# A change to a kernel

A Trainium2 kernel in raw Bass. Each change is traced through the code before it is run; then its result is given, and at the end why.

## The inputs

From the reference program:

~~~python
kernel_name = 'mk_conv_seq_d1_conv_nchw32_8a6eb4'
~~~

The reference program's inputs, by name, type and shape:

~~~text
x: float32 [8, 32, 512, 512]
L0_conv_w_yl: float32 [32, 32, 42, 42]
L0_conv_w_yh: float32 [32, 32, 3, 42, 42]
~~~

## The kernel

This version passes the check below. Lines that stand in the diff are not repeated here, as marked.

~~~python
from contextlib import ExitStack
import numpy as np
import concourse.bass as bass
from concourse import mybir
from concourse.alu_op_type import AluOpType as ALU
F32 = mybir.dt.float32
P = 128
BATCH, CHANNELS, SIZE = 8, 32, 512
IMAGES = BATCH * CHANNELS
ROW_RUN = SIZE // P
SEGS = SIZE // P
BANDS, COEFS = 2, 42
ROWS = BANDS * COEFS
NEAR, STEP3, TILE = 25, 16, 32
SLOTS = 8
TURNS = IMAGES // SLOTS
TURNS_BATCH = CHANNELS // SLOTS
GROUP = 4
# ... lines 19 to 31 stand in the diff
               -0.031582039318031156, 0.0005538422009938016, 0.004777257511010651, -0.00107730108499558])
TAPS = len(LO)
HI = LO[::-1] * np.where(np.arange(TAPS) % 2, -1.0, 1.0)
LEVELS = 4
def analysis(n, taps):
    out = (n + TAPS - 1) // 2
    pad = (2 * (out - 1) - n + TAPS) // 2
    m = np.zeros((out, n))
    for r in range(out):
        for k in range(TAPS):
            c = 2 * r + k - pad
            c = -1 - c if c < 0 else c
            c = 2 * n - 1 - c if c >= n else c
            m[r, c] += taps[k]
    return m
def synthesis(n, taps):
    m = np.zeros((2 * n + 2 - TAPS, n))
    for s in range(m.shape[0]):
        for r in range(n):
            k = s + TAPS - 2 - 2 * r
            if 0 <= k < TAPS:
                m[s, r] = taps[k]
    return m
def low(levels):
    a, s, sizes = np.eye(SIZE), np.eye(SIZE), [SIZE]
    for _ in range(levels):
        a = analysis(sizes[-1], LO) @ a
        s = s @ synthesis(a.shape[0], LO)[:sizes[-1]]
        sizes.append(a.shape[0])
    return a, s, sizes[-1]
A3H, A4, A3W = 0, 128, 464
SW, SH, EYE, NEG = 592, 1104, 1616, 1744
CONSTS = NEG + 32
def constants():
    a, s, n = low(LEVELS - 1)
    last = np.concatenate([analysis(n, t) for t in (LO, HI)])
    back = np.concatenate([s @ synthesis(COEFS, t)[:n] for t in (LO, HI)], axis=1)
    c = np.zeros((P, CONSTS))
    for g in range(SEGS):
        part = slice(TILE * g, TILE * g + TILE)
        near = slice(STEP3 * g, STEP3 * g + NEAR)
        for r in range(ROW_RUN):
            at = A3H + TILE * r
            c[part, at:at + NEAR] = a[near, P * g + r:P * g + P:ROW_RUN].T
        for m in range(GROUP):
            turned = TILE * ((g + m) % SEGS)
            c[turned:turned + NEAR, A4 + ROWS * m:A4 + ROWS * (m + 1)] = last[:, near].T
        at = A3W + TILE * g
        c[:, at:at + NEAR] = a[near, P * g:P * g + P].T
    c[:ROWS, SW:SW + SIZE] = back.T
    for r in range(ROW_RUN):
        c[:ROWS, SH + P * r:SH + P * r + P] = back[r::ROW_RUN].T
# ... lines 84 to 92 stand in the diff
        def sb(name, shape):
            return ctx.enter_context(nc.sbuf_tensor(name, shape, F32))
        def sem(name):
            return ctx.enter_context(nc.semaphore(name))
        def sems(name, n):
# ... lines 98 to 128 stand in the diff
        x_loaded = sems("x_loaded", SLOTS)
        h_done = sems("h_done", HALVES)
        h_begun = sem("h_begun")
        h_copied = sem("h_copied")
        t_done = sem("t_done")
        t_copied = sem("t_copied")
        w_done = sem("w_done")
        w_copied = sem("w_copied")
        c_done = sem("c_done")
# ... lines 138 to 149 stand in the diff
        picked = sems("picked", 2)
        s_done = sems("s_done", 2)
        s_copied = sems("s_copied", 2)
        o_done = sems("o_done", 2)
        added = sems("added", 2)
        x_stored = sems("x_stored", SLOTS)
        early_loaded = sems("early_loaded", EARLY)
        early_stored = sem("early_stored")
# ... lines 158 to 166 stand in the diff
            for c in range(SLOTS):
                sp.dma_start(x_sb[:, c], x_rows[c]).then_inc(x_loaded[c], 16)
            with sp.Fori(1, TURNS) as t:
                for c in range(SLOTS):
# ... lines 171 to 206 stand in the diff
            def refill(c, t, first):
                sp.wait_ge(x_stored[c], 16 * (t - (c < EARLY)))
                sp.dma_start(x_sb[:, c], x_rows[first + c]).then_inc(x_loaded[c], 16)
            def after_first(c):
                if 2 <= c < 2 + EARLY:
                    refill(c - 2, 2, IMAGES - 3 * SLOTS)
                elif c >= 2:
                    refill(c - 2, 1, IMAGES - 2 * SLOTS)
            def after_second(c):
                if c < 2:
                    refill(c + SLOTS - 2, 1, IMAGES - 2 * SLOTS)
                elif c >= 2 + EARLY:
                    refill(c - 2, 2, IMAGES - 3 * SLOTS)
            for c in range(0, SLOTS, 2):
                store(c, 0, IMAGES - SLOTS)
                store(c + 1, 0, IMAGES - SLOTS)
                after_first(c)
                after_first(c + 1)
            for c in range(0, SLOTS, 2):
                for d in (c, c + 1):
                    if d < EARLY:
                        sp.wait_ge(added[1], SLOTS + d + 2)
                        sp.dma_start(out_rows[IMAGES - 2 * SLOTS + d], early[d]).then_inc(early_stored, 16)
                    else:
                        store(d, 1, IMAGES - 2 * SLOTS)
                after_second(c)
                after_second(c + 1)
            with sp.Fori(2, TURNS - 1) as t:
                first = t * -SLOTS + (IMAGES - SLOTS)
                after = t * -SLOTS + (IMAGES - 2 * SLOTS)
                for c in range(0, SLOTS, 2):
                    store(c, t, first)
                    store(c + 1, t, first)
                    for d in (c, c + 1):
                        if d < 2:
                            refill(d + SLOTS - 2, t, first)
                        else:
                            refill(d - 2, t + 1, after)
            for c in range(0, SLOTS, 2):
                store(c, TURNS - 1, 0)
                store(c + 1, TURNS - 1, 0)
                for d in (c, c + 1):
                    if d < 2:
                        refill(d + SLOTS - 2, TURNS - 1, 0)
            sp.wait_ge(early_stored, 16 * EARLY)
            for c in range(SLOTS):
                sp.wait_ge(x_stored[c], 16 * (TURNS - (c < EARLY)))
# ... lines 254 to 261 stand in the diff
                for m in range(GROUP):
                    pe.wait_ge(x_loaded[GROUP * a + m], 16 * (t + 1))
                pe.wait_ge(h_copied, GROUP * n)
                pe.sem_inc(h_begun, 1)
                for r in range(ROW_RUN):
                    for g in range(SEGS):
                        part = slice(TILE * g, TILE * g + TILE)
                        for m in range(GROUP):
                            to = TILE * ((g + m) % SEGS)
                            last = nc.tensor.matmul(ps[to:to + TILE, m], const[part, A3H + TILE * r:A3H + TILE * r + TILE],
                                                    x_sb[part, GROUP * a + m, r], start=r == 0, stop=r == ROW_RUN - 1)
                last.then_inc(h_done[a], 1)
            def turn_stage(a, t, m):
                n = GROUP * (HALVES * t + a) + m
                pe.wait_ge(h_copied, n + 1)
                if m >= 2:
                    pe.wait_ge(t_copied, n - 1)
                else:
                    pe.wait_ge(t_copied, GROUP * (HALVES * t + a))
                for k in range(SEGS):
                    last = nc.tensor.matmul(ps[:, 4 + m % 2, ROWS * k:ROWS * k + ROWS], along_h[:, m, P * k:P * k + P],
                                            const[:, A4 + ROWS * m:A4 + ROWS * (m + 1)], start=True, stop=True)
                last.then_inc(t_done, 1)
            def w_stage(n, after=None):
                pe.wait_ge(t_copied, GROUP * n + GROUP)
                if after is not None:
                    pe.wait_ge(m_copied, STEPS * after + STEPS)
                for k in range(SEGS):
                    at = A3W + TILE * k
                    last = nc.tensor.matmul(ps[TILE * k:TILE * k + TILE, 6, 0:GROUP * ROWS], const[:, at:at + TILE],
                                            turned[:, k].rearrange("p m r -> p (m r)"), start=True, stop=True)
                last.then_inc(w_done, 1)
            def last_stage(n):
                pe.wait_ge(w_copied, n + 1)
                pe.wait_ge(c_copied, n)
                nc.tensor.matmul(ps[0:ROWS, 7, 0:GROUP * ROWS], const[:, A4:A4 + ROWS], third,
                                 start=True, stop=True).then_inc(c_done, 1)
            def channels_stage(v, b):
                if v == 0:
                    pe.wait_ge(c_copied, CHANNELS // GROUP * (b + 1))
# ... lines 302 to 308 stand in the diff
                last.then_inc(m_done, 1)
            def turn1(t, first=False, batch=None):
                for a in range(HALVES):
                    n = HALVES * t + a
                    h_stage(a, t)
                    before = not first or a > 0
                    if before:
                        w_stage(n - 1, after=batch if a else None)
                    turn_stage(a, t, 0)
                    if before:
                        last_stage(n - 1)
                    for m in range(1, GROUP):
                        turn_stage(a, t, m)
                        if batch is not None and a == 0:
                            channels_stage(2 * m - 2, batch)
                            channels_stage(2 * m - 1, batch)
            turn1(0, first=True)
            with pe.Fori(1, TURNS_BATCH) as t:
                turn1(t)
            with pe.Fori(1, BATCH) as b:
                turn1(TURNS_BATCH * b, batch=b - 1)
                with pe.Fori(1, TURNS_BATCH) as r:
                    turn1(TURNS_BATCH * b + r)
            w_stage(HALVES * TURNS - 1)
# ... lines 333 to 367 stand in the diff
                                            start=True, stop=True, is_transpose=True)
                last.then_inc(d_done, 1)
            def spread_stage(c, t):
                p, n = c % 2, SLOTS // 2 * t + c // 2
                pe.wait_ge(picked[p], n + 1)
                pe.wait_ge(s_copied[p], n + 1)
                nc.tensor.matmul(ps[0:ROWS, p], pick[:, p], const[:, SW:SW + SIZE],
                                 start=True, stop=True).then_inc(s_done[p], 1)
            def out_stage(c, t):
                p, n = c % 2, SLOTS * t + c
                pe.wait_ge(s_copied[p], SLOTS // 2 * t + c // 2 + 2)
                for half in range(2):
                    pe.wait_ge(added[half], n + 1)
                    for k in (2 * half, 2 * half + 1):
                        last = nc.tensor.matmul(ps[:, 2 + k], const[:, SH + P * k:SH + P * k + P], spread[:, p],
                                                start=True, stop=True)
                    last.then_inc(o_done[half], 1)
            def turn2(t, last=False, batch=None):
                for c in range(SLOTS):
                    if c < SLOTS - 1:
                        spread_stage(c + 1, t)
                    elif not last:
                        spread_stage(0, t + 1)
                    out_stage(c, t)
# ... lines 392 to 400 stand in the diff
                    turn2(TURNS_BATCH * k + r)
                turn2(TURNS_BATCH * k + TURNS_BATCH - 1, batch=k + 1)
            with pe.Fori(TURNS - TURNS_BATCH, TURNS - 1) as t:
                turn2(t)
            turn2(TURNS - 1, last=True)
# ... lines 406 to 414 stand in the diff
            def copy_c(n):
                i = (GROUP * n) & (CHANNELS - GROUP)
                act.wait_ge(c_done, n + 1)
                nc.scalar.copy(coef[0:ROWS, :, bass.ds(i, GROUP)],
                               ps[0:ROWS, 7, 0:GROUP * ROWS].rearrange("p (m r) -> p r m", m=GROUP),
                               ).then_inc(c_copied, 1)
# ... lines 421 to 427 stand in the diff
                for a in range(HALVES):
                    for m in range(GROUP):
                        copy_h(a, t, m)
                    if not first or a > 0:
                        copy_c(HALVES * t + a - 1)
                    if batch is not None and a == 0:
                        for v in range(STEPS):
                            copy_m(v, batch)
            turn1(0, first=True)
            with act.Fori(1, TURNS_BATCH) as t:
                turn1(t)
            with act.Fori(1, BATCH) as b:
                turn1(TURNS_BATCH * b, batch=b - 1)
                with act.Fori(1, TURNS_BATCH) as r:
                    turn1(TURNS_BATCH * b + r)
# ... lines 443 to 490 stand in the diff
                p, n = c % 2, SLOTS // 2 * t + c // 2
                act.wait_ge(s_done[p], n + 1)
                act.wait_ge(o_done[1], SLOTS * t + c)
                nc.scalar.copy(spread[0:ROWS, p], ps[0:ROWS, p]).then_inc(s_copied[p], 1)
            def turn2(t, last=False, batch=None):
                for c in range(SLOTS):
                    if batch is not None and 2 <= c <= 4:
                        copy_delta(2 * (c - 2), batch)
                        copy_delta(2 * (c - 2) + 1, batch)
                    if c < SLOTS - 2:
# ... lines 501 to 507 stand in the diff
                    elif not last:
                        copy_spread(0, t + 1)
# ... lines 510 to 518 stand in the diff
            with act.Fori(0, BATCH - 1) as k:
                with act.Fori(0, TURNS_BATCH - 1) as r:
                    turn2(TURNS_BATCH * k + r)
                turn2(TURNS_BATCH * k + TURNS_BATCH - 1, batch=k + 1)
            with act.Fori(TURNS - TURNS_BATCH, TURNS - 1) as t:
                turn2(t)
            turn2(TURNS - 1, last=True)
        @block.vector
        def _(dve):
            for a in range(2):
                dve.sem_inc(added[a], 1)
            nc.vector.memset(diag[:], 0.0).then_inc(diag_cleared, 1)
            def copy_turned(a, t, m):
                dve.wait_ge(t_done, GROUP * (HALVES * t + a) + m + 1)
                nc.vector.tensor_copy(turned[:, :, m], ps[:, 4 + m % 2, 0:SEGS * ROWS].rearrange("p (k r) -> p k r", k=SEGS),
                                      ).then_inc(t_copied, 1)
            def copy_w(n):
                dve.wait_ge(w_done, n + 1)
                nc.vector.tensor_copy(third, ps[:, 6, 0:GROUP * ROWS]).then_inc(w_copied, 1)
            def turn1(t, first=False):
                for a in range(HALVES):
                    if not first or a > 0:
                        copy_w(HALVES * t + a - 1)
                    for m in range(GROUP):
                        copy_turned(a, t, m)
            turn1(0, first=True)
# ... lines 545 to 571 stand in the diff
                    part = rows[:, 2 * half:2 * half + 2]
                    nc.vector.tensor_tensor(part, ps[:, 2 + 2 * half:4 + 2 * half], part,
                                            ALU.add).then_inc(added[half], 1)
            for c in range(SLOTS):
                add(c, 0, x_sb[:, c])
            for c in range(SLOTS):
                if c < EARLY:
                    dve.wait_ge(early_loaded[c], 16)
                    add(c, 1, early[c])
                else:
                    dve.wait_ge(x_loaded[c], 16 * (TURNS + 1))
                    add(c, 1, x_sb[:, c])
            with dve.Fori(2, TURNS) as t:
                for c in range(SLOTS):
                    dve.wait_ge(x_loaded[c], 16 * (TURNS + t - (c < EARLY)))
                    add(c, t, x_sb[:, c])
def kernel(x, L0_conv_w_yl, L0_conv_w_yh):
    import concourse.bacc as bacc
    from concourse.bass_utils import run_bass_kernel_spmd
    w = np.concatenate([np.asarray(L0_conv_w_yl)[:, :, None], np.asarray(L0_conv_w_yh)], axis=2)
    w = w.reshape(CHANNELS, CHANNELS, BANDS, BANDS, COEFS, COEFS)
    w = w.transpose(0, 1, 3, 4, 2, 5).reshape(CHANNELS, CHANNELS, LINES, Q, PARTS, U)
# ... lines 594 to 601 stand in the diff
    out = nc.dram_tensor("out", (BATCH, CHANNELS, SIZE, SIZE), F32, kind="ExternalOutput").ap()
    wavelet_mix_kernel(nc, *args, out)
    r = run_bass_kernel_spmd(nc, [arrays], core_ids=[0])
    return r.results[0]["out"]
~~~

## The check

Each version is built for the chip and then run in the instruction-level simulator with its race detector on. The run must end, and the outputs must be finite and agree with the reference within bounds. A version can fail by a data race, a semaphore race, a deadlock, NaN or inf, wrong values, a read of memory that it has not written, or a refusal by the build. The simulator fills memory that was never written with NaN and refuses most reads of bytes that still belong to an earlier tile.

## Change 1, to the kernel above

~~~diff
--- before.py
+++ after.py
@@ -19,13 +19,15 @@
 HALVES = SLOTS // GROUP
 Q = 4
 LINES = ROWS // Q
-STEPS = -(-LINES // 4)
 FULL = LINES // 4
+STEPS = FULL + 1
 U = 14
 PARTS = ROWS // U
-WBUFS = 3
+GROUP3 = PARTS // 2
 QB = Q * BATCH
 W_CHUNK = U * 4 * CHANNELS
+REST = (U, U // 2)
+REST_BANK = 4
 EARLY = 6
 LO = np.array([0.11154074335008017, 0.4946238903983854, 0.7511339080215775, 0.3152503517092432,
                -0.22626469396516913, -0.12976686756709563, 0.09750160558707936, 0.02752286553001629,
@@ -84,9 +86,11 @@
     c[:, EYE:EYE + P] = np.eye(P)
     c[:, NEG:NEG + 32] = -np.tile(np.eye(32), (4, 1))
     return c.astype(np.float32)
-def lines(v):
-    return 4 if v < FULL else LINES - 4 * FULL
-def wavelet_mix_kernel(nc, x, w_full, w_rest, consts, out):
+def lines(s):
+    return 4 if s else 1
+def first_row(s):
+    return 4 * Q * (s - 1) if s else 4 * Q * FULL
+def wavelet_mix_kernel(nc, x, w_full, w_left_in, consts, out):
     x_rows = x.rearrange("b i (p r) w -> (b i) p r w", r=ROW_RUN)
     out_rows = out.rearrange("b i (p r) w -> (b i) p r w", r=ROW_RUN)
     with ExitStack() as ctx:
@@ -98,31 +102,51 @@
             return [sem(f"{name}{i}") for i in range(n)]
         const = sb("const", [P, CONSTS])
         x_sb = sb("x_sb", [P, SLOTS, ROW_RUN, SIZE])
-        mix_sb = sb("mix_sb", [P, STEPS, BATCH, 4, ROWS])
+        mix_sb = sb("mix_sb", [P, STEPS, 4, ROWS, BATCH])
         pick = sb("pick", [P, 2, ROWS])
-        spread = sb("spread", [P, 2, SIZE])
+        now = sb("now", [P, 4, GROUP3 * U, BATCH])
+        assert 4 * GROUP3 * U * BATCH >= 2 * SIZE
+        first_stage = const[:, 0:Q * ROWS]
+        assert Q * ROWS <= SW
+        spread = now[:].rearrange("p l u b -> p (l u b)")[:, 0:2 * SIZE].rearrange("p (a w) -> p a w", a=2)
         IMAGE = ROW_RUN * SIZE
-        work = sb("work", [P, EARLY * IMAGE])
-        along_h = work[:, 0:GROUP * SIZE].rearrange("p (m w) -> p m w", m=GROUP)
-        at = GROUP * SIZE
+        RING = 2 * IMAGE + CHANNELS * ROWS
+        DIAG = RING + PARTS * W_CHUNK
+        WORK = DIAG + 2 * 4 * U * QB
+        work = sb("work", [P, WORK])
+        along_h = work[:, 0:IMAGE].rearrange("p (m w) -> p m w", m=GROUP)
+        at = IMAGE
         turned = work[:, at:at + SEGS * GROUP * ROWS].rearrange("p (k m r) -> p k m r", k=SEGS, m=GROUP)
         at += SEGS * GROUP * ROWS
         third = work[:, at:at + GROUP * ROWS]
-        at += GROUP * ROWS
-        coef = work[:, at:at + CHANNELS * ROWS].rearrange("p (r i) -> p r i", i=CHANNELS)
-        used = at + CHANNELS * ROWS
-        free = (EARLY * IMAGE - used) // IMAGE
-        early = work[:, :].rearrange("p (a r w) -> p a r w", a=EARLY, r=ROW_RUN)
-        early = [early[:, (e - free) % EARLY] for e in range(EARLY)]
-        both = sb("both", [P, WBUFS * W_CHUNK + 2 * 4 * U * QB])
-        w_sb = both[:, 0:WBUFS * W_CHUNK].rearrange("p (a n) -> p a n", a=WBUFS)
-        at = WBUFS * W_CHUNK
-        diag = both[:, at:at + 2 * 4 * U * QB].rearrange(
-            "p (a l u n) -> p a l u n", a=2, l=4, u=U)
-        delta = both[:, 0:2 * CHANNELS * ROWS].rearrange("p (a r) -> p a r", r=ROWS)
-        assert 2 * CHANNELS * ROWS <= at
-        stage = both[:, at:at + STEPS * Q * ROWS].rearrange("p (v r) -> p v r", v=STEPS)
+        assert at + GROUP * ROWS <= 2 * IMAGE
+        coef = work[:, 2 * IMAGE:RING].rearrange("p (r i) -> p r i", i=CHANNELS)
+        w_sb = work[:, RING:DIAG].rearrange("p (a n) -> p a n", a=PARTS)
+        w_left = work[:, RING + 4 * W_CHUNK:RING + 4 * W_CHUNK + ROWS * CHANNELS].rearrange(
+            "p (r o) -> p r o", o=CHANNELS)
+        assert ROWS * CHANNELS <= 2 * W_CHUNK
+        diag = work[:, DIAG:WORK].rearrange("p (a l u n) -> p a l u n", a=2, l=4, u=U)
+        early = [0, IMAGE] + [RING + IMAGE * e for e in range(EARLY - 2)]
+        early = [work[:, e:e + IMAGE].rearrange("p (r w) -> p r w", r=ROW_RUN) for e in early]
+        APART = -(-(RING + IMAGE * (EARLY - 2) - 2 * IMAGE) // ROWS)
+        at = 2 * IMAGE + (APART + CHANNELS) * ROWS
+        delta = work[:, 2 * IMAGE:at].rearrange("p (a r) -> p a r", r=ROWS)
+        assert at + STEPS * Q * ROWS <= WORK
+        stage = work[:, at:at + STEPS * Q * ROWS].rearrange("p (v r) -> p v r", v=STEPS)
         ps = ctx.enter_context(nc.psum_tensor("ps", [P, 8, 512], F32))
+        def diag_of(j):
+            return diag[:, j % 2, :, 0:REST[j] if j < 2 else U]
+        def lines_of(j):
+            if j < 2:
+                at = 4 * REST[0] * j
+                return mix_sb[:, 0, 0, at:at + 4 * REST[j]].rearrange("p (l u) b -> p l u b", l=4)
+            v, c = divmod(j - 2, PARTS)
+            return mix_sb[:, v + 1, :, U * c:U * c + U]
+        def left_of(j, l):
+            u = REST[j]
+            at = 4 * REST[0] * j + u * l
+            of = ps[32 * l:32 * l + 32, REST_BANK + j, 0:u * QB].rearrange("p (u q b) -> p q u b", q=Q, b=BATCH)
+            return mix_sb[0:CHANNELS, 0, :, at:at + u], of
         const_loaded = sem("const_loaded")
         cleared = sem("cleared")
         diag_cleared = sem("diag_cleared")
@@ -138,12 +162,17 @@
         c_copied = sem("c_copied")
         m_done = sem("m_done")
         m_copied = sem("m_copied")
-        w_loaded = sems("w_loaded", WBUFS)
+        left_loaded = sem("left_loaded")
+        w_loaded = sems("w_loaded", PARTS)
+        neg_begun = sem("neg_begun")
+        now_copied = sem("now_copied")
+        first_staged = sem("first_staged")
+        neg_done = sem("neg_done")
         low_built = sems("low_built", 2)
         high_built = sems("high_built", 2)
         mixed = sems("mixed", 2)
-        mixed_copied = sems("mixed_copied", 2)
-        first_staged = sem("first_staged")
+        mixed_copied = sem("mixed_copied")
+        left_copied = sem("left_copied")
         staged = sem("staged")
         d_done = sem("d_done")
         d_copied = sem("d_copied")
@@ -158,9 +187,8 @@
         block = ctx.enter_context(nc.Block())
         @block.gpsimd
         def _(pool):
-            nc.gpsimd.memset(mix_sb[:, FULL], 0.0).then_inc(cleared, 1)
+            nc.gpsimd.memset(mix_sb[:, 0], 0.0).then_inc(cleared, 1)
             nc.gpsimd.memset(pick[:], 0.0).then_inc(cleared, 1)
-            nc.gpsimd.memset(spread[:], 0.0).then_inc(cleared, 1)
         @block.sync
         def _(sp):
             sp.dma_start(const[:], consts).then_inc(const_loaded, 16)
@@ -171,36 +199,28 @@
                     if c % GROUP == 0:
                         sp.wait_ge(h_done[c // GROUP], t)
                     sp.dma_start(x_sb[:, c], x_rows[SLOTS * t + c]).then_inc(x_loaded[c], 16)
-            def load_w(c, v, weights):
-                sp.dma_start(w_sb[:, c % WBUFS, 0:weights.shape[-1]], weights).then_inc(w_loaded[c % WBUFS], 16)
-            def weights_used(c, v):
-                sp.wait_ge(mixed[c % 2], PARTS // 2 * v + c // 2 + 2)
+            def load_w(p):
+                sp.dma_start(w_sb[:, p % PARTS], w_full[p]).then_inc(w_loaded[p % PARTS], 16)
+            def pieces_mixed(j):
+                sp.wait_ge(mixed[j % 2], j // 2 + 1)
             def load_early(e):
                 sp.dma_start(early[e], x_rows[IMAGES - 2 * SLOTS + e]).then_inc(early_loaded[e], 16)
-            for c in range(WBUFS):
-                load_w(c, 0, w_full[c])
-            for e in range(free):
+            sp.dma_start(w_left, w_left_in).then_inc(left_loaded, 16)
+            for p in range(4):
+                load_w(p)
+            sp.wait_ge(t_done, TURNS * SLOTS)
+            load_early(0)
+            sp.wait_ge(c_done, TURNS * HALVES)
+            load_early(1)
+            for p in range(4, PARTS * FULL):
+                if p < PARTS:
+                    pieces_mixed(1)
+                else:
+                    pieces_mixed(p - PARTS + 2)
+                load_w(p)
+            for e in range(2, EARLY):
+                pieces_mixed(PARTS * (FULL - 1) + e - 1 + 2)
                 load_early(e)
-            for c in range(WBUFS, PARTS):
-                weights_used(c - WBUFS, 0)
-                load_w(c, 0, w_full[c])
-                sp.wait_ge(m_done, STEPS * BATCH)
-                load_early(free + c - WBUFS)
-            with sp.Fori(1, FULL) as v:
-                for c in range(PARTS):
-                    if c < WBUFS:
-                        weights_used(c + PARTS - WBUFS, v - 1)
-                    else:
-                        weights_used(c - WBUFS, v)
-                    load_w(c, v, w_full[PARTS * v + c])
-            for e in range(free + WBUFS, EARLY):
-                load_early(e)
-            for c in range(PARTS):
-                if c < WBUFS:
-                    weights_used(c + PARTS - WBUFS, FULL - 1)
-                else:
-                    weights_used(c - WBUFS, FULL)
-                load_w(c, FULL, w_rest[c])
             def store(c, t, first):
                 sp.wait_ge(added[1], SLOTS * t + c + 2)
                 sp.dma_start(out_rows[first + c], x_sb[:, c]).then_inc(x_stored[c], 16)
@@ -254,8 +274,8 @@
         @block.tensor
         def _(pe):
             for a in range(2):
-                pe.sem_inc(mixed[a], 1)
                 pe.sem_inc(o_done[a], 1)
+            pe.sem_inc(d_copied, 1)
             pe.wait_ge(const_loaded, 16)
             def h_stage(a, t):
                 n = HALVES * t + a
@@ -302,7 +322,7 @@
                 if v >= 2:
                     pe.wait_ge(m_copied, STEPS * b + v - 1)
                 for n in range(lines(v)):
-                    h = Q * (4 * v + n)
+                    h = first_row(v) + Q * n
                     last = nc.tensor.matmul(ps[:, 6 + v % 2, P * n:P * n + ROWS],
                                             coef[0:ROWS, h:h + Q].rearrange("p q i -> p (q i)"),
                                             const[0:ROWS, EYE:EYE + ROWS], start=True, stop=True, is_transpose=True)
@@ -333,35 +353,93 @@
             last_stage(HALVES * TURNS - 1)
             for v in range(STEPS):
                 channels_stage(v, BATCH - 1)
-            def mix(c, v, n):
-                a, wb = c % 2, c % WBUFS
-                w = w_sb[:, wb, 0:U * n * CHANNELS].rearrange("p (u l o) -> p u l o", u=U, l=n)
-                pe.wait_ge(low_built[a], PARTS // 2 * v + c // 2 + 1)
-                pe.wait_ge(high_built[a], PARTS // 2 * v + c // 2 + 1)
-                pe.wait_ge(mixed_copied[a], PARTS // 2 * v + c // 2 + 1)
-                for l in range(n):
-                    nc.tensor.matmul(ps[32 * l:32 * l + 32, a, 0:U * QB], const[:, NEG:NEG + CHANNELS],
-                                     diag[:, a, l].rearrange("p u n -> p (u n)"), start=True, stop=False)
-                pe.wait_ge(w_loaded[wb], 16 * (PARTS // WBUFS * v + c // WBUFS + 1))
-                for u in range(U):
-                    for l in range(n):
-                        last = nc.tensor.matmul(ps[32 * l:32 * l + 32, a, QB * u:QB * u + QB],
+            def take_away(g, i, n):
+                if i == 0:
+                    pe.wait_ge(now_copied, (n + 4) // 4 if type(n) is int else n)
+                else:
+                    pe.wait_ge(neg_done, n)
+                pe.sem_inc(neg_begun, 1)
+                for j in range(GROUP3):
+                    c, q = GROUP3 * g + j, (i + j) % Q
+                    part = slice(32 * q, 32 * q + 32)
+                    for l in range(4):
+                        to = ps[32 * l:32 * l + 32, c, 0:U * QB].rearrange("p (u q b) -> p q u b", q=Q, b=BATCH)
+                        last = nc.tensor.matmul(to[:, q], const[part, NEG:NEG + CHANNELS],
+                                                now[part, l, U * j:U * j + U], start=i == 0, stop=False)
+                last.then_inc(neg_done, 1)
+            def mix_left(j):
+                u_all = REST[j]
+                pe.wait_ge(low_built[j], 1)
+                pe.wait_ge(high_built[j], 1)
+                for l in range(4):
+                    nc.tensor.matmul(ps[32 * l:32 * l + 32, REST_BANK + j, 0:u_all * QB], const[:, NEG:NEG + CHANNELS],
+                                     diag_of(j)[:, l].rearrange("p u n -> p (u n)"), start=True, stop=False)
+                pe.wait_ge(left_loaded, 16)
+                for u in range(u_all):
+                    for l in range(4):
+                        last = nc.tensor.matmul(ps[32 * l:32 * l + 32, REST_BANK + j, QB * u:QB * u + QB],
+                                                w_left[:, 4 * REST[0] * j + u_all * l + u], diag[:, j, l, u],
+                                                start=False, stop=u == u_all - 1)
+                last.then_inc(mixed[j], 1)
+            def mix(c, v, columns):
+                a = c % 2
+                w = w_sb[:, c].rearrange("p (u l o) -> p u l o", u=U, l=4)
+                if columns.start == 0:
+                    pe.wait_ge(low_built[a], PARTS // 2 * v + c // 2 + 2)
+                    pe.wait_ge(high_built[a], PARTS // 2 * v + c // 2 + 2)
+                    pe.wait_ge(w_loaded[c], 16 * v + 16)
+                for u in columns:
+                    for l in range(4):
+                        last = nc.tensor.matmul(ps[32 * l:32 * l + 32, c, QB * u:QB * u + QB],
                                                 w[:, u, l], diag[:, a, l, u], start=False, stop=u == U - 1)
-                last.then_inc(mixed[a], 1)
+                if columns.stop == U:
+                    last.then_inc(mixed[a], 1)
+            def first_coefs(v):
+                pe.wait_ge(first_staged, v + 1)
+                pe.wait_ge(d_copied, v + 1)
+                for q in range(Q):
+                    last = nc.tensor.matmul(ps[0:ROWS, 6, P * q:P * q + P], first_stage[:, ROWS * q:ROWS * (q + 1)],
+                                            const[:, EYE:EYE + P], start=True, stop=True, is_transpose=True)
+                last.then_inc(d_done, 1)
+            early_half, late_half = range(0, U // 2), range(U // 2, U)
+            take_away(0, 0, 0)
+            take_away(0, 1, 1)
+            mix_left(0)
+            take_away(0, 2, 2)
+            mix_left(1)
+            take_away(0, 3, 3)
             with pe.Fori(0, FULL) as v:
-                for c in range(PARTS):
-                    mix(c, v, 4)
-            for c in range(PARTS):
-                mix(c, FULL, lines(FULL))
-            for a in range(2):
-                pe.wait_ge(mixed_copied[a], STEPS * PARTS // 2 + 1)
-            def coefs_stage(v, k, first=False):
-                if first:
-                    pe.wait_ge(first_staged, v + 1)
-                else:
-                    pe.wait_ge(staged, STEPS * (k - 1) + v + 1)
-                if v >= 2:
-                    pe.wait_ge(d_copied, STEPS * k + v - 1)
+                n = 8 * v + 4
+                mix(0, v, early_half)
+                pe.wait_ge(mixed_copied, 4 + PARTS * v)
+                pe.wait_ge(left_copied, 4)
+                take_away(1, 0, 2 * v + 2)
+                mix(0, v, late_half)
+                take_away(1, 1, n + 1)
+                mix(1, v, early_half)
+                take_away(1, 2, n + 2)
+                mix(1, v, late_half)
+                take_away(1, 3, n + 3)
+                mix(2, v, early_half)
+                mix(2, v, late_half)
+                first_coefs(v)
+                mix(3, v, early_half)
+                pe.wait_ge(mixed_copied, 4 + PARTS * v + GROUP3)
+                take_away(0, 0, 2 * v + 3)
+                mix(3, v, late_half)
+                take_away(0, 1, n + 5)
+                mix(4, v, early_half)
+                take_away(0, 2, n + 6)
+                mix(4, v, late_half)
+                take_away(0, 3, n + 7)
+                mix(5, v, early_half)
+                mix(5, v, late_half)
+            for c in range(GROUP3):
+                nc.tensor.matmul(ps[:, c, 0:BATCH], const[:, EYE:EYE + P], const[:, EYE:EYE + BATCH], start=False, stop=True)
+            first_coefs(FULL)
+            def coefs_stage(v, k):
+                pe.wait_ge(staged, STEPS * (k - 1) + v + 1)
+                pe.wait_ge(d_copied, STEPS * k + v)
                 for q in range(Q):
                     last = nc.tensor.matmul(ps[0:ROWS, 6 + v % 2, P * q:P * q + P],
                                             stage[:, v, ROWS * q:ROWS * (q + 1)], const[:, EYE:EYE + P],
@@ -392,9 +470,8 @@
                     if batch is not None and 1 <= c <= 3:
                         coefs_stage(2 * (c - 1), batch)
                         coefs_stage(2 * (c - 1) + 1, batch)
-            for v in range(STEPS):
-                coefs_stage(v, 0, first=True)
-            pe.wait_ge(cleared, 3)
+            pe.wait_ge(cleared, 2)
+            pe.wait_ge(now_copied, 2 * FULL + 1)
             spread_stage(0, 0)
             with pe.Fori(0, BATCH - 1) as k:
                 with pe.Fori(0, TURNS_BATCH - 1) as r:
@@ -406,9 +483,8 @@
         @block.scalar
         def _(act):
             for a in range(2):
-                act.sem_inc(mixed_copied[a], 1)
                 act.sem_inc(s_copied[a], 1)
-            act.wait_ge(cleared, 3)
+            act.wait_ge(cleared, 2)
             def copy_h(a, t, m):
                 act.wait_ge(h_done[a], t + 1)
                 nc.scalar.copy(along_h[:, m], ps[:, m]).then_inc(h_copied, 1)
@@ -421,7 +497,7 @@
             def copy_m(v, b):
                 n = lines(v)
                 act.wait_ge(m_done, STEPS * b + v + 1)
-                nc.scalar.copy(mix_sb[:, v, b, 0:n],
+                nc.scalar.copy(mix_sb[:, v, 0:n, :, b],
                                ps[:, 6 + v % 2, 0:P * n].rearrange("p (l r) -> p l r", l=n)[:, :, 0:ROWS],
                                ).then_inc(m_copied, 1)
             def turn1(t, first=False, batch=None):
@@ -443,48 +519,61 @@
             copy_c(HALVES * TURNS - 1)
             for v in range(STEPS):
                 copy_m(v, BATCH - 1)
-            def build_high(c, v, n):
-                a = c % 2
-                act.wait_ge(mixed[a], PARTS // 2 * v + c // 2 + 1)
-                for q in range(Q - 1, Q):
-                    part = slice(32 * q, 32 * q + 32)
-                    src = mix_sb[part, v, :, 0:n, U * c:U * c + U].rearrange("p b l u -> p l u b")
-                    last = nc.scalar.copy(diag[part, a, 0:n, :, BATCH * q:BATCH * (q + 1)], src)
-                last.then_inc(high_built[a], 1)
-            def copy_mixed(c, v, n):
-                a = c % 2
-                act.wait_ge(mixed[a], PARTS // 2 * v + c // 2 + 2)
-                nc.scalar.copy(mix_sb[0:32 * n, v, :, :, U * c:U * c + U],
-                               ps[0:32 * n, a, 0:U * QB].rearrange("p (u q b) -> p b q u", q=Q, b=BATCH),
-                               ).then_inc(mixed_copied[a], 1)
+            def build_high(j):
+                a, part = j % 2, slice(32 * (Q - 1), 32 * Q)
+                if j >= 2:
+                    act.wait_ge(mixed[a], j // 2)
+                nc.scalar.copy(diag_of(j)[part, :, :, BATCH * (Q - 1):BATCH * Q], lines_of(j)[part]).then_inc(high_built[a], 1)
+            def copy_mixed(j):
+                act.wait_ge(mixed[j % 2], j // 2 + 1)
+                v, c = divmod(j - 2, PARTS)
+                nc.scalar.copy(mix_sb[:, v + 1, :, U * c:U * c + U],
+                               ps[:, c, 0:U * QB].rearrange("p (u q b) -> p q u b", q=Q, b=BATCH),
+                               ).then_inc(mixed_copied, 1)
+            def copy_left(j, l):
+                act.wait_ge(mixed[j], 1)
+                to, of = left_of(j, l)
+                nc.scalar.copy(to, of).then_inc(mixed_copied, 1)
+            def copy_delta(v, k):
+                n, h = lines(v), first_row(v)
+                bank = (6 + v % 2) if type(k) is not int else 6
+                act.wait_ge(d_done, STEPS * k + v + 1)
+                to = delta[0:ROWS, bass.ds(APART * (k & 1), CHANNELS), h:h + Q * n]
+                of = ps[0:ROWS, bank].rearrange("p (q l o) -> p o l q", q=Q, l=4)[:, :, 0:n]
+                nc.scalar.copy(to.rearrange("p o (l q) -> p o l q", q=Q), of).then_inc(d_copied, 1)
+            def copy_first(v):
+                act.wait_ge(mixed_copied, 4 + PARTS * v)
+                if v:
+                    act.wait_ge(d_done, v)
+                else:
+                    act.wait_ge(left_copied, 4)
+                nc.scalar.copy(first_stage[:].rearrange("p (q r) -> p q r", q=Q), mix_sb[:, v, :, :, BATCH - 1],
+                               ).then_inc(first_staged, 1)
             act.wait_ge(diag_cleared, 1)
-            act.wait_ge(m_copied, STEPS * BATCH)
-            build_high(0, 0, 4)
-            build_high(1, 0, 4)
-            with act.Fori(0, FULL - 1) as v:
-                for c in range(PARTS):
-                    copy_mixed(c, v, 4)
-                    build_high((c + 2) % PARTS, v + (c + 2) // PARTS, 4)
-            for c in range(PARTS):
-                copy_mixed(c, FULL - 1, 4)
-                after = FULL - 1 + (c + 2) // PARTS
-                build_high((c + 2) % PARTS, after, lines(after))
-            for c in range(PARTS):
-                copy_mixed(c, FULL, lines(FULL))
-                if c + 2 < PARTS:
-                    build_high(c + 2, FULL, lines(FULL))
+            act.wait_ge(m_copied, STEPS * (BATCH - 1) + 1)
+            build_high(0)
+            build_high(1)
+            for j in range(2):
+                for l in range(2):
+                    copy_left(j, l)
+                if j == 0:
+                    act.wait_ge(m_copied, STEPS * BATCH)
+                build_high(j + 2)
+            copy_first(0)
+            for j in range(2, 2 + PARTS * FULL):
+                copy_mixed(j)
+                if j + 2 < 2 + PARTS * FULL:
+                    build_high(j + 2)
+                if (j - 2) % PARTS == PARTS - 1:
+                    copy_first((j - 2) // PARTS + 1)
+                if (j - 2) % PARTS == 2:
+                    copy_delta((j - 2) // PARTS, 0)
             def copy_stage(v, k):
-                nc.scalar.copy(stage[:, v], mix_sb[:, v, BATCH - 1 - k].rearrange("p q r -> p (q r)"),
+                nc.scalar.copy(stage[:, v].rearrange("p (q r) -> p q r", q=Q), mix_sb[:, v, :, :, BATCH - 1 - k],
                                ).then_inc(staged, 1)
-            def copy_delta(v, k):
-                n, h = lines(v), 4 * Q * v
-                act.wait_ge(d_done, STEPS * k + v + 1)
-                to = delta[0:ROWS, bass.ds(CHANNELS * (k & 1), CHANNELS), h:h + Q * n]
-                of = ps[0:ROWS, 6 + v % 2].rearrange("p (q l o) -> p o l q", q=Q, l=4)[:, :, 0:n]
-                nc.scalar.copy(to.rearrange("p o (l q) -> p o l q", q=Q), of).then_inc(d_copied, 1)
             def pick_image(c, t):
                 p, n = c % 2, SLOTS // 2 * t + c // 2
-                o = CHANNELS * ((t >> 2) & 1) + CHANNELS - SLOTS - SLOTS * (t & 3) + c
+                o = APART * ((t >> 2) & 1) + CHANNELS - SLOTS - SLOTS * (t & 3) + c
                 act.wait_ge(s_done[p], n)
                 nc.scalar.copy(pick[0:ROWS, p], delta[0:ROWS, o]).then_inc(picked[p], 1)
             def copy_spread(c, t):
@@ -501,7 +590,7 @@
                         pick_image(c + 2, t)
                     elif not last:
                         if batch is not None and c == SLOTS - 2:
-                            act.wait_ge(d_copied, STEPS * (batch + 1))
+                            act.wait_ge(d_copied, STEPS * (batch + 1) + 1)
                         pick_image(c + 2 - SLOTS, t + 1)
                     if c < SLOTS - 1:
                         copy_spread(c + 1, t)
@@ -510,9 +599,9 @@
                     if batch is not None and c <= 2:
                         copy_stage(2 * c, batch)
                         copy_stage(2 * c + 1, batch)
-            for v in range(STEPS):
-                copy_delta(v, 0)
-            act.wait_ge(d_copied, STEPS)
+            copy_delta(FULL, 0)
+            act.wait_ge(d_copied, STEPS + 1)
+            act.wait_ge(now_copied, 2 * FULL + 1)
             pick_image(0, 0)
             pick_image(1, 0)
             copy_spread(0, 0)
@@ -545,27 +634,45 @@
             with dve.Fori(1, TURNS) as t:
                 turn1(t)
             copy_w(HALVES * TURNS - 1)
-            def build_low(c, v, n):
-                a = c % 2
-                dve.wait_ge(mixed[a], PARTS // 2 * v + c // 2 + 1)
+            def build_low(j):
+                a = j % 2
+                if j >= 2:
+                    dve.wait_ge(mixed[a], j // 2)
                 for q in range(Q - 1):
                     part = slice(32 * q, 32 * q + 32)
-                    src = mix_sb[part, v, :, 0:n, U * c:U * c + U].rearrange("p b l u -> p l u b")
-                    last = nc.vector.tensor_copy(diag[part, a, 0:n, :, BATCH * q:BATCH * (q + 1)], src)
+                    last = nc.vector.tensor_copy(diag_of(j)[part, :, :, BATCH * q:BATCH * (q + 1)], lines_of(j)[part])
                 last.then_inc(low_built[a], 1)
+            def copy_left(j, l):
+                dve.wait_ge(mixed[j], 1)
+                to, of = left_of(j, l)
+                nc.vector.tensor_copy(to, of).then_inc(left_copied, 1)
+            def copy_now(n):
+                if n:
+                    dve.wait_ge(neg_done, 4 * n)
+                at = GROUP3 * U * (n % 2)
+                nc.vector.tensor_copy(now[:], mix_sb[:, n // 2 + 1, :, at:at + GROUP3 * U]).then_inc(now_copied, 1)
             dve.wait_ge(diag_cleared, 1)
-            with dve.Fori(0, FULL) as v:
-                dve.wait_ge(m_copied, STEPS * (BATCH - 1) + v + 1)
-                for c in range(PARTS):
-                    build_low(c, v, 4)
+            dve.wait_ge(m_copied, STEPS * (BATCH - 1) + 1)
+            build_low(0)
+            build_low(1)
             dve.wait_ge(m_copied, STEPS * BATCH)
-            for c in range(PARTS):
-                build_low(c, FULL, lines(FULL))
-            for a in range(2):
-                dve.wait_ge(mixed_copied[a], STEPS * PARTS // 2 + 1)
-            for v in range(STEPS):
-                nc.vector.tensor_copy(stage[:, v], mix_sb[:, v, BATCH - 1].rearrange("p q r -> p (q r)"),
-                                      ).then_inc(first_staged, 1)
+            copy_now(0)
+            for j in range(2):
+                for l in range(2, 4):
+                    copy_left(j, l)
+                build_low(j + 2)
+                if j == 0:
+                    copy_now(1)
+            for j in range(4, 2 + PARTS * FULL):
+                v, c = divmod(j - 2, PARTS)
+                if c == 1:
+                    copy_now(2 * v + 1)
+                if c == 4 and v + 1 < FULL:
+                    copy_now(2 * v + 2)
+                elif c == 4:
+                    dve.wait_ge(neg_done, 8 * FULL)
+                    nc.vector.memset(spread, 0.0).then_inc(now_copied, 1)
+                build_low(j)
             def add(c, t, rows):
                 for half in range(2):
                     dve.wait_ge(o_done[half], SLOTS * t + c + 2)
@@ -594,8 +701,8 @@
     w = w.transpose(2, 4, 3, 0, 5, 1)
     full = w[:4 * FULL].reshape(FULL, 4, PARTS, P, U, CHANNELS).transpose(0, 2, 3, 4, 1, 5)
     full = np.ascontiguousarray(full.reshape(FULL * PARTS, P, U * 4 * CHANNELS))
-    rest = np.ascontiguousarray(w[4 * FULL].reshape(PARTS, P, U * CHANNELS))
-    arrays = {"x": np.ascontiguousarray(x), "w_full": full, "w_rest": rest, "consts": constants()}
+    left = w[4 * FULL].transpose(1, 2, 0, 3, 4).reshape(P, ROWS * CHANNELS)
+    arrays = {"x": np.ascontiguousarray(x), "w_full": full, "w_left": np.ascontiguousarray(left), "consts": constants()}
     nc = bacc.Bacc("TRN2", target_bir_lowering=False, num_devices=1,
                    dynamic_dma_scratch_size=1024)
     args = [nc.dram_tensor(k, a.shape, F32, kind="ExternalInput").ap() for k, a in arrays.items()]
~~~

### Trace

1. The diff, in order.
- Constants: FULL=5, STEPS=6, GROUP3=3, REST=(14,7), REST_BANK=4. The remainder line becomes step 0, through `lines` and `first_row`.
- Buffers: `mix_sb` is reordered and `now` added. `spread` aliases `now`, `first_stage` aliases `const`, and `both` folds into `work`.
- Semaphores: `left_loaded`, `neg_begun`, `now_copied`, `neg_done`, `left_copied` are new. `mixed_copied` becomes one, and `d_copied` gets an initial increment on PE.
- Pool: `cleared` reaches 2.
- Sync: `w_left`, unrolled weight loads and early loads.
- PE: `take_away`, `mix_left`, half `mix`, `first_coefs`, closing matmuls.
- ACT: `copy_left`, `copy_first`, `copy_mixed(j)`, `copy_delta` bank and APART.
- DVE: `copy_now`, half of `copy_left`, memset of `spread`.
- Host: `w_left` layout.

2. Space in bytes per partition. const 7104, x_sb 65536, mix_sb 64512, pick 672, now 5376. RING=4096+2688=6784, DIAG=6784+10752=17536, WORK=21120, so work is 84480. The sum is 227680. The old sum was 226912. 224 KiB less the 1024 scratch is about 228,200, leaving about 500. All sizes are multiples of 32. It fits, tightly.

3. Aliases in `work`. along_h is 0-2048, turned 2048-3392, third 3392-3728, coef 4096-6784. Ring chunks of 1792 start at 6784, with chunk 4 at 13952. w_left is 13952-16640. early[2..5] run 6784 to 14976. APART=ceil(10880/84)=130, so delta half 1 is 15016-17704 and stage 17704-19720, under 21120. Delta half 0 is the coef area and ends where early[2] starts. The bounds agree.

4. Are early loads late enough? `sp.wait_ge(t_done, TURNS * SLOTS)` is 256, the last read of along_h. c_done 64 is the last read of third and follows the reads of turned. early[e], e≥2, waits for piece 25+e. e=2 needs chunks 0 and 1, and piece 27 is c=1 at v=4. e=5 needs chunks 3 and 4, and piece 30 is c=4. Each matches.

5. Weights: p=4,5 overwrite w_left after `pieces_mixed(1)`, which is mix_left(1) complete. PE matmuls complete in program order, so mix_left(0) is done too. p=6 waits for piece 2, the user of chunk 0, and the last p=29 waits for piece 25, v=3 c=5. PE waits `16 * v + 16` per chunk, with no second DMA in flight on that semaphore.

6. Diag counts: piece j=2+6v+c needs low_built ≥ j//2+1 = 3v+c//2+2, as coded. Builders wait mixed ≥ j//2, meaning piece j-2 is finished. For j=0,1 the memset gate `diag_cleared` on ACT and own order on DVE serve. Diag off-diagonal zeros stay, since only block columns are written.

7. Step 0 layout: lines_of(0) is rows 0-55 and lines_of(1) rows 56-83 of line 0. left_of writes rows 56j+u·l, all four q, partitions 0-31. These overlap rows that piece j alone reads, and mixed[j]≥1 means that both builders were consumed. The host's transpose(1,2,0,3,4) gives (Q,Ci,PARTS,U,Co), and index 56j+u_all·l+u selects the same row. Delta takes l=0 only (n=1), so old input in partitions 32-127 is not picked.

8. Do ACT and DVE collide in banks 4/5? ACT reads quadrants 0,1 and DVE 2,3. The Trainium skill's PSUM page says that different quadrants of one bank may be accessed together. PE reuses banks 4,5 after mixed_copied ≥ 4 and left_copied ≥ 4, which are 2+2 each from the two engines.

9. take_away and row tiles. Within one call j selects another bank with another row tile. The same bank sees another row tile in the next call, after neg_done: 1,2,3, then n+1..n+3 and n+5..n+7 with n=8v+4. At v=0: 5,6,7,9,10,11; at v=4: 37,38,39,41,42,43, each equal to the count already reached. This heeds the PSUM page's warning on row tiles. take_away(0,3) followed by mix(0,0) goes from rows 96-127 to full height, which overlaps those rows, and PE keeps order.

10. Accumulation bits: start only at i=0, once per bank and quadrant. Later q columns find clear bits and overwrite; after i=3 all 448 columns are set, and mix adds. For group 0 in the next v, take_away waits mixed_copied ≥ 4+6v+3, c=0..2 copied. Group 1 waits 4+6v. Correct arithmetic: -now at (u,q,b) plus the weight product.

11. `now`: copy_now(n) waits neg_done 4n. DVE order: copy_now(0), copy_left(0), build 2, copy_now(1), then copy_now(2) at j=6, copy_now(3) at j=9. PE needs 2v+2 and 2v+3. copy_now(2) needs neg_done 8, reached after mix(1,0), whose build 3 is earlier. copy_now(3) needs 12, before mix(4,0) late. copy_now(9) makes 10 at v=4. The last take_away(0,0) needs 11: the memset after neg_done 40 supplies it. It reads zeros plus old finite tail data, and its result in banks 0-2 is never read. No cycle appears.

12. Is mix_sb overwritten before copy_now reads it? copy_mixed follows mixed, which follows take_away, which follows now_copied. Closed.

13. The spread alias: 1024 of 1344 elements, memset on all partitions, so rows 84-127 are zero. ACT waits now_copied 11, and copy_spread waits s_done, which lies after the last take_away on PE. The closing matmuls at start=False write 8 columns, and spread_stage then starts anew.

14. first_stage overwrites const 0-336, A3H and part of A4. copy_first(0) follows mixed pieces, so all phase-one PE reads are complete; A3W starts at 464 and SW at 592. copy_first(v) waits d_done v before overwriting and mixed_copied 4+6v before reading.

15. d_copied has increments from PE and ACT. PE's precedes every PE wait and matmul; ACT's first follows d_done 1. So the order is fixed. first_coefs(v) waits v+1, meaning v deltas. copy_delta(v,0) sits after copy_mixed of c=2, and first_coefs(v) after mix(2,v), needing nothing later. Final: `STEPS + 1` = 7. In batches, coefs_stage at k=1, v=0 waits 6, five deltas; bank 6 might still hold delta 5, but `staged` comes from ACT after its own wait for 7. For k=2, 12 means eleven deltas, through v=4 on bank 6. Good.

16. Remaining operands: copies have at most three free dims (4,14,8); both matmul operands in take_away start at 32q. Start quadrants of input and output differ in copy_left, with one input only. `neg_begun` has no waiter. copy_m with register b in the last dim steps 8 elements. m_copied 43 is v=0 of batch 7. channels_stage reads first_row(v)+Q·n, 80 for v=0, and copy_delta places it at 80 again.

17. Weighing: no ordering gap or index fault was found. The riskiest access is the reuse of `now` as `spread` with the last surplus take_away, closed by `dve.wait_ge(neg_done, 8 * FULL)` and s_done order. Residual risks are the about 500 bytes of room and the closing matmuls' group treatment. The forecast is a pass.

Verdict before the run: it passes the check (chance of passing: 82 in 100).

### Result

The version passed the check. It also gave the right result on a Trainium2 chip.

## Why change 1 passed

A near version failed with a data race:

~~~text
RaceCondition: Single-core race (core 0)
READ(mix_sb) without proper synchronization with prior op WRITE(mix_sb) which is Activation instruction #371, but this READ is only synchronized with Activation instructions through #370.
Prior Instruction I-2895 : ACT TensorCopy wait:S[mixed0]>=1 out=[dt.float32@mix_sb_set:[[16128, 32], [672, 4], [1, 112]]] in=[dt.float32@ps_set+2048:[[4096, 32], [8, 4], [32, 14], [1, 8]]]  update:S[mixed_copied]++1
Current Instruction I-2908 : ACT TensorCopy wait:S[left_copied]>=4 out=[dt.float32@const_set:[[1776, 128], [1, 336]]] in=[dt.float32@mix_sb_set+7:[[16128, 128], [8, 336]]]  update:S[first_staged]++1
~~~

From that version to this one:

~~~diff
--- before.py
+++ after.py
@@ -435,4 +435,6 @@
                 mix(5, v, early_half)
                 mix(5, v, late_half)
+            for c in range(GROUP3):
+                nc.tensor.matmul(ps[:, c, 0:BATCH], const[:, EYE:EYE + P], const[:, EYE:EYE + BATCH], start=False, stop=True)
             first_coefs(FULL)
             def coefs_stage(v, k):
@@ -541,4 +543,5 @@
                 nc.scalar.copy(to.rearrange("p o (l q) -> p o l q", q=Q), of).then_inc(d_copied, 1)
             def copy_first(v):
+                act.wait_ge(mixed_copied, 4 + PARTS * v)
                 if v:
                     act.wait_ge(d_done, v)
@@ -667,7 +670,8 @@
                 if c == 4 and v + 1 < FULL:
                     copy_now(2 * v + 2)
+                elif c == 4:
+                    dve.wait_ge(neg_done, 8 * FULL)
+                    nc.vector.memset(spread, 0.0).then_inc(now_copied, 1)
                 build_low(j)
-            dve.wait_ge(neg_done, 8 * FULL)
-            nc.vector.memset(spread, 0.0).then_inc(now_copied, 1)
             def add(c, t, rows):
                 for half in range(2):
~~~

The delicate place is `copy_first(0)`. It reads `mix_sb[:, v, :, :, BATCH - 1]` over all 128 partitions just after four ACT and four DVE `copy_left` copies have written parts of step 0. `act.wait_ge(left_copied, 4)` covers the DVE copies only. `act.wait_ge(mixed_copied, 4 + PARTS * v)` covers ACT's own: at v=0 the threshold is 4, which is two pieces times two quadrants. Later it is 4+6v, all copies of the step being read.

The near version lacks that line. Its message names I-2895, which reads `ps_set+2048` (bank 4) under `mixed0>=1` and updates `mixed_copied`: `copy_left(0, 0)` on ACT. The reader, I-2908, waits only for `left_copied>=4`, reads `mix_sb_set+7` and writes `const_set`: `copy_first(0)`. Both are ACT instructions, so issue order alone did not count. That rule comes from the message. The VectorE page of the Trainium skill agrees, reporting stale same-engine reads without a semaphore, a ScalarE accumulator output among them. The near version on a chip is not run. The message does not concern the closing matmuls or the moved memset.

The trace in hindsight. The forecast was right. Step 14 decided it: it names "mixed_copied 4+6v before reading", the wait that the near version lacks, though it does not say that the producers are on the same engine.

Step 6 is false where it says "own order on DVE serve". DVE has its own `dve.wait_ge(diag_cleared, 1)` before `build_low(0)`, and program order would not have been enough.

Step 11 is false where it puts neg_done 12 "before mix(4,0) late". In the PE order `take_away(0, 3, n + 7)`, which brings the count to 12 at v=0, follows `mix(4, v, late_half)`. The build that this mix needs is j=6, ahead of copy_now(3) at j=9, so there is still no cycle.

Step 17 ranked the `now`/`spread` reuse as riskiest; the fault reported for the near version is at `copy_first`. Yet the near version's memset place was unsound too, by reading: it came after `build_low(31)`, which waits for piece 29, whose late half follows the `take_away(0, 0, 2 * v + 3)` that needs the memset's count of 11. The message does not report that cycle. The pass settles the doubts over the about 500 bytes of room and the closing matmuls.

To carry over. When a change splits the writes of a buffer between two engines and one of them then reads it, check that the read is ordered behind the writes of both: the other engine's by a wait, its own engine's by a wait or an explicit drain.
